# A change to a kernel

A Trainium2 kernel in raw Bass. Each change is traced through the code before it is run; then its result is given, and at the end why.

## The inputs

From the reference program:

~~~python
kernel_name = 'mk_vit_tower_d1_tok_img768_r4_37714f'
~~~

The reference program's inputs, by name, type and shape:

~~~text
x: float32 [64, 3, 112, 112]
L0_tok_ln1_g: float32 [3840]
L0_tok_ln1_b: float32 [3840]
L0_tok_w1: float32 [3840, 192]
L0_tok_b1: float32 [192]
L0_tok_ln2_g: float32 [960]
L0_tok_ln2_b: float32 [960]
L0_tok_w2: float32 [960, 192]
L0_tok_b2: float32 [192]
L0_attn_ln_g: float32 [192]
L0_attn_ln_b: float32 [192]
L0_attn_qw: float32 [192, 192]
L0_attn_qb: float32 [192]
L0_attn_kw: float32 [192, 192]
L0_attn_kb: float32 [192]
L0_attn_vw: float32 [192, 192]
L0_attn_vb: float32 [192]
L0_attn_inw: float32 [576, 192]
L0_attn_inb: float32 [576]
L0_attn_mow: float32 [192, 192]
L0_attn_mob: float32 [192]
L0_attn_ow: float32 [192, 192]
L0_attn_ob: float32 [192]
L0_ffn_norm1_w: float32 [192]
L0_ffn_norm1_b: float32 [192]
L0_ffn_qkv_w: float32 [576, 192]
L0_ffn_qkv_b: float32 [576]
L0_ffn_proj_w: float32 [192, 192]
L0_ffn_proj_b: float32 [192]
L0_ffn_norm2_w: float32 [192]
L0_ffn_norm2_b: float32 [192]
L0_ffn_w_gate: float32 [192, 8]
L0_ffn_W1: float32 [8, 192, 768]
L0_ffn_b1: float32 [8, 768]
L0_ffn_W2: float32 [8, 768, 192]
L0_ffn_b2: float32 [8, 192]
~~~

## The kernel

This version passes the check below. Parts that the changes do not touch are left out, as marked.

~~~python
from contextlib import ExitStack
import concourse.bass as bass
from concourse import mybir
F32 = mybir.dt.float32
BF16 = mybir.dt.bfloat16
I32 = mybir.dt.int32
U32 = mybir.dt.uint32
ALU = mybir.AluOpType
ACT = mybir.ActivationFunctionType
X = mybir.AxisListType.X
P = 128
B = 64
G = 7
T = G * G
D = 192
H2 = D // 2
EPS = 1e-5
CELL = 16
NC = 8
CH = 3
KC = CELL * CELL * CH // P
PATCH = 5 * CELL * CELL * CH
WAVE = PATCH // 4
NA = 7 * B
NB = 6 * B
WH = 6
WHD = D // WH
NWT = 11
ORDER = (0, 1, 2, 3, 4, 8, 9, 10, 5, 6, 7)
GELUS = ((48, 66), (0, 22), (22, 42), (42, 48))
POS = 66
FRONT = 0
STAT = 34
AH = 12
AHD = D // AH
NP = B // 2
E = 8
HID = 768
HC = HID // P
LOW = D - P
W1C = HID + HID // 2
ROWS = 128
NT = (2 * B * T + E * (ROWS - 1)) // ROWS
R = B * T + ROWS
DX = D + 1
NROW = E * R + ROWS
FAR = 1 << 20
TT = (T + 1) // 2
PIECES = [(q, lo, hi) for lo, hi in ((0, T - 1), (T - 1, T)) for q in range(2)]
UNIT_AT = [(1, 2, 16), (2, 1, 16), (3, 0, 32)]
C_ID = 0
C_MK = C_ID + P
C_INV = C_MK + 10
C_SIX = C_INV + 4
C_KM = C_SIX + 2
C_NH = C_KM + 6
C_EPS = C_NH + 2
C_EI = C_EPS + 2
C_VAL = C_EI + E
C_ER = C_VAL + 2
C_J = C_ER + E
C_L8 = C_J + NT
C_TRI = C_L8 + E * E
C_ROW = C_TRI + P
C_SW = C_ROW + 2 * NP
C_SC = C_SW + 6 * STAT
NCONST = C_SC + 2
def run_slots(eng, n, depth, slot, unroll=2, start=0, stop=None):
    def at(t, k, u, full):
        def item(lag):
            if not full and not 0 <= t - lag < n:
                return None
            return (t - lag, (u - lag) % unroll, k + (u - lag) // unroll)
        return item
    first = -(-(depth - 1) // unroll)
    last = n // unroll
    for t in range(start, first * unroll if stop is None else stop):
        slot(at(t, t // unroll, t % unroll, False))
    if stop is not None:
        return
    with eng.Fori(first, last) as k:
        for u in range(unroll):
            slot(at(unroll * k + u, k, u, True))
    for t in range(last * unroll, n + depth - 1):
        slot(at(t, t // unroll, t % unroll, False))
class Windows:
    def __init__(self, nc, ctx, sb, sem, A, const, ones, xnT, wqkv, colg, mowT, owT, hall, base_d, pe1, pt1, pp, s):
        self.A = A
        self.mowR = sb("mowR", [P, H2])
        self.nc, self.const, self.ones, self.xnT, self.wqkv, self.colg, self.mowT, self.owT = nc, const, ones, xnT, wqkv, colg, mowT, owT
        self.hall, self.base_d, self.pe1, self.pt1, self.pp, self.s = hall, base_d, pe1, pt1, pp, s
# ... lines 92 to 118 left out
        def add_up(item):
            if not item(0):
                return
            i = item(0)[0]
            if not isinstance(i, int) or i < NWT - 1:
                pool.wait_ge(self.w_prod, i + 2)
            if not isinstance(i, int) or i > 0:
                pool.wait_ge(self.o_T, i)
            pool.wait_ge(self.w_pv, i + 1)
            nc.gpsimd.tensor_tensor(self.ob[:], self.pv[:, :, 0], self.pv[:, :, 1], ALU.add)
            pool.drain()
            nc.gpsimd.tensor_tensor(self.ob[:], self.ob[:], self.pv[:, :, 2], ALU.add).then_inc(self.w_o, 1)
# ... lines 131 to 134 left out
        pe1, pt1, pp, stg = self.pe1, self.pt1, self.pp, self.stg
# ... lines 136 to 183 left out
    def stage(self, act, i, u):
        if isinstance(i, int) and i < 2:
            act.wait_ge(self.s["tok_mm"], 25)
        else:
            act.wait_ge(self.stg_used, i - 1)
        for h in range(2):
            src = self.xnT[:, h, FRONT + 6 * ORDER[i]:FRONT + 6 * ORDER[i] + 6, :].rearrange("p (w s) b -> p s w b", s=3)
            last = self.nc.scalar.activation(self.stg[0:H2, u, h].rearrange("p s (w b) -> p s w b", w=2), src, ACT.Copy)
        last.then_inc(self.stg_set, 1)
    def scalar(self, act, begin):
        nc = self.nc
        pe1, pt1, pp, gall, colg = self.pe1, self.pt1, self.pp, self.gall, self.colg
        def gelu(n):
            act.drain()
            part = gall[:, :, GELUS[n][0]:GELUS[n][1]].rearrange("p h t b -> p h (t b)")
            nc.scalar.activation(part, part, ACT.Gelu).then_inc(self.gelu_set, 1)
        def qkv(i, u, s):
            if s == 0 and not (isinstance(i, int) and i < 2):
                act.wait_ge(self.qkv_free, i - 1)
            act.wait_ge(self.qkv_mm, 3 * i + s + 1)
            b = 2 * ((u + s) % 2)
            y = pp if isinstance(i, int) and i == 0 and s == 1 else pe1[:, b:b + 2]
            nc.scalar.activation(self.qkv[:, u, s].rearrange("p (n f) -> p n f", n=2), y[:, :, 0:288], ACT.Copy).then_inc(self.qkv_out, 1)
# ... lines 207 to 241 left out
    def set_ones_row(self, dve):
        self.nc.vector.memset(self.stg[H2:H2 + 1, :, 1].rearrange("p u s n -> p u (s n)"), 1.0).then_inc(self.ones_row, 1)
    def pool_tokens(self, dve, src, dst, n):
        v, xnT = self.nc.vector, self.xnT
        out = xnT[:, :, dst:dst + n, :]
        x = [xnT[:, :, src + q:src + q + 3 * n - 2:3, :] for q in range(3)]
        v.tensor_tensor(out, x[0], x[1], ALU.add)
        dve.drain()
        v.tensor_tensor(out, out, x[2], ALU.add)
        dve.drain()
        v.tensor_scalar(out, out, 1 / 3, None, ALU.mult)
# ... lines 253 to 306 left out
    def sync(self, sp, bs_st, heads):
# ... lines 308 to 311 left out
        rows = self.base_d.rearrange("t (i q) d -> q t i d", q=2)
        for q in range(2):
            sp.dma_start(self.hall[q * B:q * B + T], rows[q, 0:T]).then_inc(self.s["base_ld"], 16)
            sp.dma_start(self.hall[q * B + T:(q + 1) * B], rows[q, 0:B - T]).then_inc(self.s["base_ld"], 16)
        sp.wait_ge(self.s["fold_out"], 2)
        sp.dma_start(self.accT[H2:H2 + 1, 1], self.ones[0:NP]).then_inc(self.acc_row, 16)
        sp.wait_ge(self.so_out, NWT)
        heads.load_weights(sp)
class Heads:
    def __init__(self, nc, ctx, sb, sem, A, const, ones, colg, x2, kbd, hall, wins, xs_d, yy_d, out, pe1, pt1, pp, s):
        self.nc, self.A, self.const, self.ones, self.colg, self.x2, self.kbd, self.hall = nc, A, const, ones, colg, x2, kbd, hall
        self.wins, self.xs_d, self.yy_d, self.out = wins, xs_d, yy_d, out
        self.pe1, self.pt1, self.pp, self.s = pe1, pt1, pp, s
# ... lines 325 to 341 left out
        self.on = sb("on", [P, D])
        self.onT = sb("onT", [P, 2, P])
        self.xn = sb("xn", [P, 2, D])
        self.xsrc = sb("xsrc", [P, 2, 2, DX])
# ... lines 346 to 355 left out
        self.dst = sb("dst", [P, 2, 2], I32)
        self.zero = sb("zero", [P, DX])
        self.mf = sb("mf", [P, 6, NT * E])
        self.nf = sb("nf", [P, 4, E])
        self.wqk = sb("wqk", [P, 2, 3 * D])
        self.wproj = sb("wproj", [P, 2, D])
        self.wgate = sb("wgate", [P, 2, E])
        self.n2 = sb("n2", [P, 2, 2])
        self.gates = sb("gates", [P, NP, 2])
        self.egs = sb("egs", [P, NP])
        self.rn = sb("rn", [P, NP, 2])
        self.meta = sb("meta", [1, 3, NT], I32)
        self.w1s = sb("w1s", [P, E, W1C])
        self.w2s = sb("w2s", [P, E, HC * D])
        self.b1s = sb("b1s", [P, E, HC])
        self.b2s = sb("b2s", [P, E, D])
        self.xdum = sb("xdum", [P, 2])
        self.yixs = sb("yixs", [P, NT], I32)
        self.yix = sb("yix", [P, 2], I32)
        self.yl = x2[:].rearrange("p (a i k) d -> p a i k d", a=4, i=4)
        self.a_var, self.a_r, self.a_x, self.a_xh, self.a_T, self.a_xT = sem("a_var"), sem("a_r"), sem("a_x"), sem("a_xh"), sem("a_T"), sem("a_xT")
        self.a_kk, self.a_qkv, self.a_q, self.a_v, self.a_k, self.b_s, self.b_sub = sem("a_kk"), sem("a_qkv"), sem("a_q"), sem("a_v"), sem("a_k"), sem("b_s"), sem("b_sub")
        self.b_ex, self.b_pT, self.b_pTo, self.b_pv, self.b_on = sem("b_ex"), sem("b_pT"), sem("b_pTo"), sem("b_pv"), sem("b_on")
        self.c_T, self.c_out, self.c_proj, self.c_var, self.c_r = sem("c_T"), sem("c_out"), sem("c_proj"), sem("c_var"), sem("c_r")
        self.c_x, self.c_nT, self.d_out, self.d_lg, self.d_oh = sem("c_x"), sem("c_nT"), sem("d_out"), sem("d_lg"), sem("d_oh")
        self.d_rank, self.d_eg, self.d_dst, self.d_src = sem("d_rank"), sem("d_eg"), sem("d_dst"), sem("d_src")
        self.pad_set, self.mix_mm, self.mix_out, self.hw_ld, self.init, self.tot, self.meta_set = sem("pad_set"), sem("mix_mm"), sem("mix_out"), sem("hw_ld"), sem("init"), sem("tot"), sem("meta_set")
        self.zero_st, self.e_T, self.e_xT, self.e_h, self.e_g = sem("zero_st"), sem("e_T"), sem("e_xT"), sem("e_h"), sem("e_g")
        self.e_y, self.e_out, self.y_free, self.dum_set = sem("e_y"), sem("e_out"), sem("y_free"), sem("dum_set")
        self.o_st, self.res_set, self.d_lgo, self.xs_used, self.o_set = sem("o_st"), sem("res_set"), sem("d_lgo"), sem("xs_used"), sem("o_set")
        self.scat = [sem("scat0"), sem("scat1")]
        self.e_w = [sem("e_w0"), sem("e_w1")]
        self.ew_ld, self.e_wc, self.y2_set = sem("ew_ld"), sem("e_wc"), sem("y2_set")
        self.e_st = [sem("e_st0"), sem("e_st1")]
        self.y_ld = [sem(f"y_ld{n}") for n in range(4)]
    def store(self, eng, n, q):
        eng.wait_ge(self.o_set, n + 1)
        for half, lo, hi in PIECES:
            if half == q:
                dst = self.out.rearrange("(i q) t d -> q t i d", q=2)[q, lo:hi, 4 * n:4 * n + 4]
                eng.dma_start(dst, self.hall[q * B + lo:q * B + hi, 4 * n:4 * n + 4]).then_inc(self.o_st, 16)
    def area(self, g):
        bank = self.pt1[:, 1] if g % 2 == 0 else self.pe1[:, 3]
        return bank[:, 0:2 * D].rearrange("p (i d) -> p i d", i=2)
    def mix(self, pe, pieces):
        mm, accT, owT = self.nc.tensor.matmul, self.wins.accT, self.wins.owT
        for g in pieces:
            if g >= 2:
                pe.wait_ge(self.mix_out, g - 1)
            for n in range(2):
                mm(self.area(g)[:, n], accT[0:H2, 0, 2 * g + n], owT[0:H2, 0], start=True, stop=False)
                last = mm(self.area(g)[:, n], accT[:, 1, 2 * g + n], owT[:, 1], start=False, stop=True)
            last.then_inc(self.mix_mm, 1)
    def mixed(self, dve, pieces):
        for g in pieces:
            dve.wait_ge(self.mix_mm, g + 1)
            rows = self.hall[:, 2 * g:2 * g + 2]
            self.nc.vector.tensor_tensor(rows, rows, self.area(g), ALU.add).then_inc(self.mix_out, 1)
    def zero_tails(self, eng, experts):
        for e in experts:
            at = eng.value_load(self.meta[0:1, 2, e:e + 1], min_val=0, max_val=E * R - ROWS)
            eng.dma_start(self.xs_d[bass.ds(at, ROWS)], self.zero[:]).then_inc(self.zero_st, 16)
    def pads(self, pool):
        for t in (self.wqk, self.wproj, self.wgate):
            pool.drain()
            self.nc.gpsimd.memset(t[H2:P].rearrange("p a f -> p (a f)"), 0.0).then_inc(self.pad_set, 1)
        pool.drain()
    def gpsimd(self, pool):
# ... lines 424 to 428 left out
        eps, mhalf = self.const[:, C_EPS:C_EPS + 1], self.const[:, C_NH:C_NH + 1]
        def slot(item):
# ... lines 431 to 436 left out
            if a or c:
                lo, n = (0 if a else 1), (2 if a and c else 1)
                r = st[:, 4 + lo:4 + lo + n]
                g.tensor_tensor(r, st[:, 1 + 2 * lo:2 + 2 * lo + 2 * (n - 1):2], self.const[:, C_EPS:C_EPS + n], ALU.add)
                pool.drain()
                g.tensor_tensor(r, r, self.const[:, C_NH:C_NH + n], ALU.pow)
                pool.drain()
            if a:
# ... lines 445 to 447 left out
                pool.drain()
                g.tensor_tensor(st[:, 6:7], st[:, 6:7], eps, ALU.add)
                pool.drain()
                g.tensor_tensor(st[:, 6:7], st[:, 6:7], mhalf, ALU.pow).then_inc(self.a_r, 1)
            if c:
                g.tensor_copy(st[:, 8:9], st[:, 5:6])
                g.tensor_scalar(st[:, 9:10], st[:, 2:3], st[:, 5:6], -1.0, ALU.mult, ALU.mult)
                pool.drain()
                g.tensor_copy(self.rn[:, bass.ds(c[0], 1), :].rearrange("p o k -> p (o k)"), st[:, 8:10]).then_inc(self.c_r, 1)
            if d:
                i, u, _ = d
                pool.wait_ge(self.d_src, i + 1)
                pool.wait_ge(self.d_dst, i + 1)
                g.tensor_copy(self.xsrc[:, u, :, D:DX], self.const[:, C_ROW:C_ROW + 2 * NP].rearrange("p (i k) -> p i k", k=2)[:, bass.ds(i, 1), :].rearrange("p o k -> p k o"))
                pool.drain()
                for k in range(2):
                    g.indirect_dma_start(self.xs_d[:, :], bass.IndirectOffsetOnAxis(ap=self.dst[:, u, k:k + 1], axis=0),
                                         self.xsrc[:, u, k], None, bounds_check=E * R - 1, oob_is_err=False).then_inc(self.scat[u], 16)
            else:
                pool.drain()
        run_slots(pool, NP, 9, slot)
        for n in range(0, NP, 8):
            g.tensor_tensor(self.hall[:, n:n + 8], self.hall[:, n:n + 8], self.x2[:, n:n + 8], ALU.add).then_inc(self.res_set, 1)
        pool.drain()
        held = self.xdum[:, 0:1], self.xdum[:, 1:2]
        def expert(item):
            if (a := item(4)):
                i, u, h = a
                pool.drain()
                pool.wait_ge(self.e_out, i + 1)
                pool.wait_ge(self.e_st[u], 16 * h)
                g.tensor_tensor(held[0], held[1], held[1], ALU.add)
                g.tensor_copy(self.yix[:, u:u + 1], self.yixs[:, bass.ds(i, 1)])
                pool.drain()
                g.indirect_dma_start(self.yy_d[:, :], bass.IndirectOffsetOnAxis(ap=self.yix[:, u:u + 1], axis=0),
                                     self.ys[:, u], None, bounds_check=2 * NP * P - 1, oob_is_err=False).then_inc(self.e_st[u], 16)
            if (b := item(1)):
                i, u, h = b
                pool.drain()
                pool.wait_ge(self.e_w[u], 16 * h + 16)
                g.tensor_tensor(held[0], held[1], held[1], ALU.add)
                g.tensor_copy(self.yixs[:, bass.ds(i, 1)], self.xs[:, u, D:DX]).then_inc(self.xs_used, 1)
        pool.wait_ge(self.dum_set, 1)
        run_slots(pool, NT, 5, expert)
    def clear(self, pool):
        g = self.nc.gpsimd
        def put(t, value):
            g.memset(t, value)
            pool.drain()
        pool.drain()
        put(self.pm[:], 0.0)
        put(self.vbd[:], 0.0)
        put(self.vbd[0:T, :, :, AHD:AHD + 1], 1.0)
        put(self.vbd[B:B + T, :, :, 2 * AHD + 1:2 * AHD + 2], 1.0)
        put(self.acc[:], 0.0)
        g.tensor_copy(self.acc[0:1], self.const[0:1, C_ER:C_ER + E])
        pool.drain()
        for t in (self.xT2, self.onT, self.qT, self.xnT2):
            put(t[H2:P].rearrange("p a n -> p (a n)"), 0.0)
        put(self.kbd[H2:P].rearrange("p m h g t -> p (m h g t)"), 0.0)
        put(self.zero[:], 0.0)
        put(self.xT2[H2:H2 + 1, 1], 1.0)
        put(self.onT[H2:H2 + 1, 1], 1.0)
        put(self.zero[:, D:DX], float(FAR))
        pool.drain().then_inc(self.init, 2)
    def vector(self, dve):
        nc, v, st, const, hall, x2 = self.nc, self.nc.vector, self.st, self.const, self.hall, self.x2
        pe1, pp = self.pe1, self.pp
# ... lines 516 to 522 left out
        def row(t, i):
            return t[:, bass.ds(i, 1), :].rearrange("p o d -> p (o d)")
        def slot(item):
# ... lines 526 to 562 left out
            if n0 is not None:
                dve.wait_ge(self.a_r, n0 + 1)
                v.tensor_scalar(row(x2, n0), row(hall, n0), st[:, 0:1], st[:, 4:5], ALU.subtract, ALU.mult).then_inc(self.a_x, 1)
                if isinstance(n0, int) and n0 < 5:
                    self.mixed(dve, [3 * n0 + 1, 3 * n0 + 2] if n0 else [2, 3])
            if n7 is not None:
                u, h = item(7)[1:]
                dve.wait_ge(self.d_rank, n7 + 1)
                t = self.t8
                v.tensor_tensor(t[:, 1:3], self.oh[:], self.pt1[:, 1:2, 0:E].to_broadcast([P, 2, E]), ALU.mult)
                v.tensor_tensor(self.acc[:], self.acc[:], self.ohs[:], ALU.add)
            dve.drain()
            if n7 is not None:
                v.tensor_reduce(self.df[:], t[:, 1:3], X, ALU.add)
            if n6 is not None:
                v.tensor_tensor(self.oh[:], const[:, C_EI:C_EI + E].unsqueeze(1).to_broadcast([P, 2, E]),
                                self.idx[:].unsqueeze(2).to_broadcast([P, 2, E]), ALU.is_equal)
            dve.drain()
            if n7 is not None:
                dve.wait_ge(self.scat[u], 32 * h)
                v.tensor_scalar(self.dst[:, u], self.df[:], const[:, C_VAL + 1:C_VAL + 2], None, ALU.add).then_inc(self.d_dst, 1)
            if n6 is not None:
                v.tensor_tensor(self.ohs[:], self.oh[:, 0], self.oh[:, 1], ALU.add).then_inc(self.d_oh, 1)
            if n3 is not None:
                dve.wait_ge(self.c_r, n3)
                dve.wait_ge(self.c_proj, n3 + 1)
                v.tensor_tensor(row(x2, n3), row(x2, n3), pe1[:, 2, 256:256 + D], ALU.add)
                dve.drain()
                v.bn_stats(self.bn[:, 1], row(x2, n3))
                dve.drain()
                v.bn_aggr(st[:, 2:4], self.bn[:, 1]).then_inc(self.c_var, 1)
            o = pp[:, 1, 256:256 + AH * (AHD + 1)].rearrange("p (h d) -> p h d", h=AH)
            if n2 is not None:
# ... lines 596 to 599 left out
                v.tensor_tensor(self.on[:].rearrange("p (h d) -> p h d", h=AH), o[:, :, 0:AHD],
                                self.mx2[:].unsqueeze(2).to_broadcast([P, AH, AHD]), ALU.mult).then_inc(self.b_on, 1)
            if isinstance(n0, int) and 0 < n0 < 5:
                self.mixed(dve, [3 * n0 + 3])
        run_slots(dve, NP, 8, slot)
        dve.drain().then_inc(self.tot, 1)
        dve.wait_ge(self.tot, 2)
        nf, mf = self.nf, self.mf
        cnt, cnt256, nt, cum = (nf[:, n] for n in range(4))
        ge = mf[:, 0].rearrange("p (j e) -> p j e", e=E)
        js, ers = const[:, C_J:C_J + NT], const[:, C_ER:C_ER + E]
        v.tensor_tensor(cnt, pe1[:, 3, 0:E], ers, ALU.subtract)
        dve.drain()
        v.tensor_scalar(cnt256, cnt, 1 / ROWS, None, ALU.mult)
        dve.drain()
        ng = NT // 2
        gt = mf[:, 1, 0:E * ng].rearrange("p (e m) -> p e m", e=E)
        v.tensor_tensor(gt, cnt256.unsqueeze(2).to_broadcast([P, E, ng]), js[:, 0:ng].unsqueeze(1).to_broadcast([P, E, ng]), ALU.is_gt)
        dve.drain()
        v.tensor_reduce(nt, gt, X, ALU.add)
        dve.drain()
        pr = mf[:, 2, 0:E * E].rearrange("p (e f) -> p e f", e=E)
        v.tensor_tensor(pr, const[:, C_L8:C_L8 + E * E].rearrange("p (e f) -> p e f", e=E), nt.unsqueeze(1).to_broadcast([P, E, E]), ALU.mult)
        dve.drain()
        v.tensor_reduce(cum, pr, X, ALU.add)
        dve.drain()
        v.tensor_tensor(ge, js.unsqueeze(2).to_broadcast([P, NT, E]), cum.unsqueeze(1).to_broadcast([P, NT, E]), ALU.is_ge)
        dve.drain()
        te, tl = mf[:, 3, 0:NT], mf[:, 4, 0:NT]
        v.tensor_reduce(te, ge, X, ALU.add)
        v.tensor_tensor(mf[:, 5].rearrange("p (j e) -> p j e", e=E), ge, nt.unsqueeze(1).to_broadcast([P, NT, E]), ALU.mult)
        dve.drain()
        v.tensor_reduce(tl, mf[:, 5].rearrange("p (j e) -> p j e", e=E), X, ALU.add)
        dve.drain()
        v.tensor_tensor(tl, js, tl, ALU.subtract)
        dve.drain()
        v.tensor_scalar(tl, tl, float(ROWS), None, ALU.mult)
        dve.drain()
        v.scalar_tensor_tensor(tl, te, float(R), tl, ALU.mult, ALU.add)
        dve.drain()
        v.tensor_scalar(self.meta[:, 0], te[0:1], float(E - 1), None, ALU.min)
        v.tensor_scalar(self.meta[:, 1], tl[0:1], float(E * R), None, ALU.min)
        v.tensor_tensor(self.meta[:, 2, 0:E], cnt[0:1], ers[0:1], ALU.add)
        dve.drain().then_inc(self.meta_set, 1)
        dve.wait_ge(self.d_eg, NP)
        g1, g2 = self.gates[:, :, 0], self.gates[:, :, 1]
        v.tensor_scalar(g1, self.egs[:], 1.0, None, ALU.add)
        dve.drain()
        v.reciprocal(g1, g1)
        dve.drain()
        v.tensor_tensor(g2, g1, self.egs[:], ALU.mult)
        for n in range(2):
            dve.wait_ge(self.scat[n], 16 * NP)
        v.memset(self.xdum[:], 0.0).then_inc(self.dum_set, 1)
        dve.wait_ge(self.ew_ld, 16 * 4)
        def expert(item):
            if (a := item(1)):
                i, u, h = a
                e = dve.value_load(self.meta[0:1, 0, bass.ds(i, 1)], min_val=0, max_val=E - 1)
                dve.wait_ge(self.e_g, 2 * i + 2)
                v.tensor_copy(self.b1[:, u], self.b1s[:, bass.ds(e, 1), :].rearrange("p o c -> p (o c)"))
                v.tensor_copy(self.w1[:, u], self.w1s[:, bass.ds(e, 1), :].rearrange("p o f -> p (o f)"))
                dve.drain().then_inc(self.e_wc, 1)
            if (c := item(3)):
                i, u, h = c
                e = dve.value_load(self.meta[0:1, 0, bass.ds(i, 1)], min_val=0, max_val=E - 1)
                dve.wait_ge(self.e_y, i + 1)
                dve.wait_ge(self.e_st[u], 16 * h)
                v.tensor_tensor(self.ys[:, u], pp[:, u, 0:D], self.b2s[:, bass.ds(e, 1), :].rearrange("p o d -> p (o d)"), ALU.add).then_inc(self.e_out, 1)
                dve.drain().then_inc(self.y_free, 1)
        run_slots(dve, NT, 5, expert)
        dve.wait_ge(self.res_set, NP // 8)
        for n in range(NP // 4):
            dve.wait_ge(self.y_ld[n % 4], 32 * (n // 4) + 32)
            for i in range(4):
                m = 4 * n + i
                v.scalar_tensor_tensor(hall[:, m], self.yl[:, n % 4, i, 0], self.gates[:, m, 0:1], hall[:, m], ALU.mult, ALU.add)
            dve.drain()
            dve.wait_ge(self.y2_set, n + 1)
            v.tensor_tensor(hall[:, 4 * n:4 * n + 4], hall[:, 4 * n:4 * n + 4], self.yl[:, n % 4, :, 1], ALU.add).then_inc(self.o_set, 1)
    def scalar(self, act):
        nc, f, pe1, pt1, pp, colg = self.nc, self.nc.scalar.activation, self.pe1, self.pt1, self.pp, self.colg
        act.wait_ge(self.init, 2)
        def row(t, i):
            return t[:, bass.ds(i, 1), :].rearrange("p o d -> p (o d)")
        def col(i, k):
            return self.rn[:, bass.ds(i, 1), k:k + 1].rearrange("p o k -> p (o k)")
        def slot(item):
            n0, n1, n2, n3, n4, n5, n6, n7 = (item(lag) and item(lag)[0] for lag in (0, 1, 2, 3, 4, 5, 6, 7))
            if n2 is not None:
                act.wait_ge(self.b_sub, n2 + 1)
# ... lines 691 to 703 left out
            if n2 is not None:
                for k, (lo, hi) in enumerate(((4, 6), (0, 4))):
                    act.wait_ge(self.b_pT, 2 * n2 + k + 1)
                    f(self.pT[:, lo:hi].rearrange("p h n -> p (h n)"), pe1[:, k, 0:(hi - lo) * P], ACT.Copy).then_inc(self.b_pTo, 1)
            if n0 is not None:
                act.wait_ge(self.a_x, n0 + 1)
                f(self.xh2[:], self.x2[:, bass.ds(n0, 1), :].rearrange("p o d -> p (o d)"), ACT.Copy, scale=self.st[:, 6:7]).then_inc(self.a_xh, 1)
            if n4 is not None:
                act.wait_ge(self.c_r, n4 + 1)
                f(self.xn[:, item(4)[1]], row(self.x2, n4), ACT.Identity, bias=col(n4, 1), scale=col(n4, 0)).then_inc(self.c_x, 1)
            if n0 is not None:
                act.wait_ge(self.a_T, n0 + 1)
# ... lines 716 to 723 left out
                        last = f(self.vbd[e * B:e * B + T, m, :, e * (AHD + 1):e * (AHD + 1) + AHD], src, ACT.Copy)
                last.then_inc(self.a_v, 1)
            if n6 is not None:
                u = item(6)[1]
                act.wait_ge(self.d_oh, n6 + 1)
                m8 = self.m8[:, u]
                f(self.egs[:, bass.ds(n6, 1)], m8[:, 0:1], ACT.Exp, bias=m8[:, 1:2], scale=-1.0).then_inc(self.d_eg, 1)
            if n7 is not None:
                u, h = item(7)[1:]
                act.wait_ge(self.scat[u], 32 * h)
                f(self.xsrc[:, u, :, 0:D], self.x2[:, bass.ds(n7, 1), :].to_broadcast([P, 2, D]), ACT.Identity, bias=col(n7, 1), scale=col(n7, 0)).then_inc(self.d_src, 1)
        run_slots(act, NP, 8, slot)
        act.wait_ge(self.meta_set, 1)
        self.zero_tails(act, range(1, E, 2))
        def expert(item):
            if not (b := item(1)):
                return
            i, u, h = b
            act.wait_ge(self.e_T, i + 3)
            for h in range(2):
                last = f(self.xsT[:, h], pt1[:, u, h * ROWS:(h + 1) * ROWS], ACT.Identity, bias=self.n2[:, h, 1:2], scale=self.n2[:, h, 0:1])
            last.then_inc(self.e_xT, 1)
        def hidden(item, part):
            if not (b := item(2)):
                return
            i, u, h = b
            if part == 0:
                act.wait_ge(self.e_wc, i + 1)
                act.wait_ge(self.y_free, i + 1)
                act.wait_ge(self.e_h, i + 1)
            for c in range(3 * part, 3 * part + 3):
                last = f(self.hT[:, u, c], pe1[:, 2 * u + c % 2, (c // 2) * ROWS:(c // 2 + 1) * ROWS], ACT.Gelu, bias=self.b1[:, u, c:c + 1])
            last.then_inc(self.e_g, 1)
        def both(item):
            hidden(item, 0)
            expert(item)
            hidden(item, 1)
# ... lines 761 to 770 left out
    def tensor(self, pe):
        nc, mm, T_, pe1, pt1, pp = self.nc, self.nc.tensor.matmul, self.nc.tensor.transpose, self.pe1, self.pt1, self.pp
        ident, const = self.const[:, C_ID:C_ID + P], self.const
# ... lines 774 to 778 left out
        def slot(item):
# ... lines 780 to 788 left out
            if n7 is not None:
                pe.wait_ge(self.d_oh, n7 + 1)
                pe.wait_ge(self.d_dst, n7)
                mm(pt1[:, 1, 0:E], self.ones[:], self.acc[:], start=True, stop=False)
                mm(pt1[:, 1, 0:E], const[:, C_TRI:C_TRI + P], self.ohs[:], start=False, stop=True).then_inc(self.d_rank, 1)
# ... lines 794 to 863 left out
        mm(pe1[:, 3, 0:E], self.ones[:], self.acc[:], start=True, stop=True).then_inc(self.tot, 1)
        pe.wait_ge(self.meta_set, 1)
        def expert(item):
            if (b := item(2)):
                i, u, h = b
                pe.wait_ge(self.e_xT, i + 1)
                pe.wait_ge(self.e_wc, i + 1)
                def chunk(n):
                    return pe1[:, 2 * u + n % 2, (n // 2) * ROWS:(n // 2 + 1) * ROWS]
                for n in range(HC):
                    mm(chunk(n), self.w1[:, u, n * P:(n + 1) * P], self.xsT[:, n % 2], start=(n < 2), stop=False, skip_group_check=True)
                for n in range(HC):
                    r = slice(LOW, P) if n % 2 == 0 else slice(0, LOW)
                    last = mm(chunk(n), self.w1[r, u, HID + (n // 2) * P:HID + (n // 2 + 1) * P], self.xsT[r, 1 - n % 2], start=False, stop=True, skip_group_check=True)
                last.then_inc(self.e_h, 1)
            if (a := item(1)):
                i, u, h = a
                pe.wait_ge(self.e_w[u], 16 * h + 16)
                T_(pt1[:, u, 0:ROWS], self.xs[:, u, 0:P], ident)
                T_(pt1[:, u, ROWS:2 * ROWS], self.xs[:, u, LOW:D], ident).then_inc(self.e_T, 1)
            if (c := item(3)):
                i, u, h = c
                e = pe.value_load(self.meta[0:1, 0, bass.ds(i, 1)], min_val=0, max_val=E - 1)
                pe.wait_ge(self.e_g, 2 * i + 6)
                pe.wait_ge(self.y_free, i + 1)
                for n in range(HC):
                    last = mm(pp[:, u, 0:D], self.hT[:, u, n], self.w2s[:, bass.ds(e, 1), n * D:(n + 1) * D].rearrange("p o d -> p (o d)"), start=(n == 0), stop=(n == HC - 1))
                last.then_inc(self.e_y, 1)
        pe.wait_ge(self.ew_ld, 16 * 4)
        run_slots(pe, NT, 5, expert)
    def load_weights(self, sp):
        A = self.A
        sp.wait_ge(self.pad_set, 3)
        for dst, src in ((self.wqk[0:H2], A["qkvT"]), (self.wqk[H2:H2 + 1, 1], A["qkvb"]), (self.wproj[0:H2], A["projT"]),
                         (self.wproj[H2:H2 + 1, 1], A["projb"]), (self.wgate[0:H2], A["wgate"]), (self.n2[:], A["n2"])):
            sp.dma_start(dst, src).then_inc(self.hw_ld, 16)
    def sync(self, sp):
        A, hall = self.A, self.hall
        sp.wait_ge(self.init, 2)
        sp.dma_start(self.xs_d[E * R:E * R + ROWS], self.zero[:]).then_inc(self.zero_st, 16)
        pad = self.yy_d.rearrange("(p i k) d -> p (i k) d", i=NP, k=2)[T:B]
        sp.dma_start(pad, self.zero[0:B - T, 0:D].unsqueeze(1).to_broadcast([B - T, 2 * NP, D])).then_inc(self.zero_st, 16)
        sp.wait_ge(self.mix_mm, NP // 2)
        for dst, src in ((self.w1s[:], A["W1"].rearrange("e p f -> p e f")), (self.w2s[:], A["W2"].rearrange("e p c d -> p e (c d)")),
                         (self.b1s[:], A["b1"].rearrange("e p c -> p e c")),
                         (self.b2s[:].rearrange("p e d -> p (e d)"), A["b2"].rearrange("e d -> (e d)").unsqueeze(0).to_broadcast([P, E * D]))):
            sp.dma_start(dst, src).then_inc(self.ew_ld, 16)
        sp.wait_ge(self.meta_set, 1)
        self.zero_tails(sp, range(0, E, 2))
        for n in range(2):
            sp.wait_ge(self.scat[n], 16 * NP)
        sp.wait_ge(self.zero_st, 16 * (E + 2))
        sp.wait_ge(self.d_eg, NP)
        def slot(item):
            i, u, h = item(0)
            at = sp.value_load(self.meta[0:1, 1, bass.ds(i, 1)], min_val=0, max_val=E * R)
            sp.wait_ge(self.e_T, i + 1)
            sp.wait_ge(self.xs_used, i + 1)
            sp.dma_start(self.xs[:, u], self.xs_d[bass.ds(at, ROWS)]).then_inc(self.e_w[u], 16)
        run_slots(sp, NT, 1, slot)
        sp.wait_ge(self.dum_set, 1)
        for n in range(2):
            sp.wait_ge(self.e_st[n], (NT + 1 - n) // 2 * 16)
        def load(n):
            for lo, hi in ((0, B + T - 1), (B + T - 1, B + T)):
                src = self.yy_d.rearrange("(p i k) d -> p i k d", i=NP, k=2)[lo:hi, 4 * n:4 * n + 4]
                sp.dma_start(self.yl[lo:hi, n % 4], src).then_inc(self.y_ld[n % 4], 16)
        for n in range(4):
            load(n)
# ... lines 933 to 937 left out
def build(nc, A, out):
    ctx = ExitStack()
    with ctx:
        def sem(name):
            return ctx.enter_context(nc.semaphore(name))
        def ps(name, shape):
            return ctx.enter_context(nc.psum_tensor(name, shape, F32))
        def sb(name, shape, dt=F32, to=None):
            return (to or ctx).enter_context(nc.sbuf_tensor(name, shape, dt))
        def dram(name, shape, dt=F32):
            return nc.dram_tensor(name, shape, dt, kind="Internal").ap()
# ... lines 949 to 951 left out
        const = sb("const", [P, NCONST])
# ... lines 953 to 957 left out
        x2 = sb("x2", [P, NP, D], to=e2)
# ... lines 959 to 996 left out
        pe1 = ps("pe1", [P, 4, 512])
# ... lines 998 to 1014 left out
        NTOK = 25
        s = {"xh_out": xh_out, "tok_mm": tok_mm, "fold_out": fold_out, "tok_free": tok_free, "ow_ld": sem("ow_ld"), "base_ld": sem("base_ld"), "bs_set": bs_set}
        hall = sb("hall", [P, NP, D])
# ... lines 1018 to 1022 left out
        def tile_of(r, pos):
            if pos == 3:
                return "last", 6, 14 * r + 6, 7
            i, j = (0, pos) if pos < 3 else (1, pos - 4)
            return i, 2 * j, 14 * r + 7 * i + 2 * j, 1
        eps_col = const[:, C_EPS:C_EPS + 1]
        def minus_half(n):
            return const[:, C_NH:C_NH + n]
        def back(r, pos, lag):
            if pos >= lag:
                return r, pos - lag
            return None if isinstance(r, int) and r == 0 else (r - 1, pos + 7 - lag)
        def number(tile):
            return 7 * tile[0] + tile[1]
        def is_last(tile):
            return isinstance(tile[0], int) and tile == (3, 3)
        def tiles(eng, slot, lags, hook):
# ... lines 1040 to 1044 left out
            for pos in range(4 + lags):
                if pos == 5:
                    hook()
                def at(lag, pos=pos):
                    tile = back(3, pos, lag)
                    return tile if tile[0] < 3 or tile[1] < 4 else None
                slot(at)
        @block.sync
        def _(sp):
# ... lines 1054 to 1058 left out
            def load_x(i, b):
                if b < 2:
                    sp.dma_start(xm[:, b].rearrange("p a c n -> p a (c n)"), A["xm"][bass.ds(i, 2)].rearrange("a p f -> p a f")).then_inc(x_ld[b], 16)
                else:
                    sp.dma_start(x6[:].rearrange("p a c n -> p (a c n)"), A["x6"][bass.ds(i, 1)].rearrange("a p f -> p (a f)")).then_inc(x_ld[2], 16)
            def load_raw(i, b):
                if b < 2:
                    for src, f0, f1 in (("xwa", 0, 8 * NA), ("xwb", 8 * NA, 8 * NA + 8 * NB)):
                        sp.dma_start(raw[:, f0:f1].rearrange("p (a f) -> p a f", a=2), A[src][bass.ds(i, 2)].rearrange("a p f -> p a f")).then_inc(raw_ld, 16)
                else:
                    for f0, f1 in ((0, 2048), (2048, 3072)):
                        sp.dma_start(raw[:, f0:f1], A["xw6"][bass.ds(i, 1), :, f0:f1].rearrange("a p f -> p (a f)")).then_inc(raw_ld, 16)
            load_x(0, 0)
            for dst, src in ((w2[:], A["w2"]), (trow[:], A["tok_b"]), (colg[:], A["cols"])):
# ... lines 1073 to 1080 left out
            def pair(r):
                sp.wait_ge(wave_set, 3 * r + 2)
                load_raw(2 * r + 1, 1)
                sp.wait_ge(wave_set, 3 * r + 3)
                load_raw(2 * r + 2, 0)
                sp.wait_ge(tok_mm, 7 * r + 3)
                load_x(2 * r + 2, 0)
                sp.wait_ge(tok_mm, 7 * r + 4)
                load_x(r + 1, 2)
                sp.wait_ge(wave_set, 3 * r + 4)
                load_raw(r + 1, 2)
# ... lines 1092 to 1104 left out
        def _(act):
            def squares(u, b, loads, a):
                act.wait_ge(x_ld[b], loads)
                act.wait_ge(sq_free, 2 * u + a + 1)
                src = xm[:, b, a].rearrange("p c n -> p (c n)") if b < 2 else x6[:, 2 * a:2 * a + 2].rearrange("p q c n -> p (q c n)")
                nc.scalar.activation(sqt[:, 0:src.shape[1]], src, ACT.Square).then_inc(sq_half, 1)
                if a == 1:
                    act.wait_ge(wave_set, u + 1)
                    if isinstance(u, int) and u == 0:
                        act.wait_ge(sum_mm, 1)
                    nc.scalar.activation(wsq[:, b] if b < 2 else wsq6[:], wv[:, 1 - b] if b < 2 else wv6[:], ACT.Square).then_inc(wsq_set, 1)
            def store(tile):
                _, _, t0, dt = tile_of(*tile)
                k = tile[1] % 4
                if dt == 1:
                    act.dma_start(base_d[bass.ds(t0, 2)].rearrange("t b d -> (t b) d"), bs[:, k]).then_inc(bs_st[k], 16)
                else:
                    for q in range(2):
                        act.dma_start(base_d[bass.ds(t0 + q * dt, 1)].rearrange("t b d -> (t b) d"),
                                      bs[q * B:(q + 1) * B, k]).then_inc(bs_st[k], 16)
            def put_T(tile):
                n = number(tile)
                _, _, t0, dt = tile_of(*tile)
                act.wait_ge(xh_T, n + 1)
                for h in range(2):
                    src = pt1[0:H2, tile[1] % 2, h * P:(h + 1) * P].rearrange("p (t b) -> p t b", t=2)
                    for q in range(1 if dt == 1 else 2):
                        dst = xnT[:, h, bass.ds(FRONT + t0 + q * dt, 3 - dt if dt == 1 else 1), :]
                        last = nc.scalar.activation(dst, src if dt == 1 else src[:, q:q + 1, :], ACT.Identity,
                                                    bias=colg[:, h, 1:2], scale=colg[:, h, 0:1])
                last.then_inc(xh_out, 1)
            def stats(idx, b):
                act.wait_ge(stat_mm, idx + 1)
                nc.scalar.activation(rs[0:STAT, b], pp[0:STAT, 0, 0:NB], ACT.Copy)
                nc.scalar.activation(rs[B:B + STAT, b], pp[0:STAT, 0, B:NA], ACT.Copy).then_inc(stat_out, 1)
            def fold():
                act.wait_ge(fold_mm, 1)
                for h in range(2):
                    rows = slice(0, H2 + h)
                    nc.scalar.activation(wqkv[rows, h, 0:2 * D], pp[rows, h, 0:2 * D], ACT.Copy)
                    nc.scalar.activation(wqkv[rows, h, 2 * D:3 * D], pe1[rows, 0, h * D:(h + 1) * D], ACT.Copy).then_inc(fold_out, 1)
            act.wait_ge(w_ld, 16 * 3)
            act.wait_ge(rs_set, 1)
            squares(0, 0, 16, 0)
            squares(0, 0, 16, 1)
            squares(1, 2, 16, 0)
            def slot(at):
                if (tile := at(0)):
                    r, pos = tile
# ... lines 1154 to 1184 left out
        def _(pool):
# ... lines 1186 to 1203 left out
            def root(n, k):
                pool.wait_ge(var_set, n + 1)
                nc.gpsimd.tensor_tensor(st1[:, k, 12:14], st1[:, k, 4:6], minus_half(2), ALU.pow).then_inc(var_r, 1)
# ... lines 1207 to 1223 left out
            add_squares(0, 0, 1)
            def slot(at):
                if (tile := at(0)):
                    r, pos = tile
# ... lines 1228 to 1246 left out
        def _(dve):
# ... lines 1248 to 1269 left out
            def waves(u, b):
# ... lines 1271 to 1282 left out
                dve.drain().then_inc(wave_set, 1)
            def slot(at):
                t0, t1, t2 = at(0), at(1), at(2)
                if t0:
# ... lines 1287 to 1369 left out
        def _(pe):
# ... lines 1371 to 1377 left out
            def sums2():
                pe.wait_ge(w_ld, 16 * 3)
                for n in range(8):
                    k = 64 if n == 7 else P
                    last = mm(pp[0:2, 1, 0:D], gb[0:k, :, 30 + n], w2[0:k, n], start=(n == 0), stop=(n == 7))
                last.then_inc(sum_mm, 1)
            def biases():
                pe.wait_ge(sums_set, 1)
                row = [ident[0:2, n:n + 1].to_broadcast([2, P]) for n in range(2)]
                mm(pp[:, 0, 256:256 + D], row[1], sums[:, 0], start=True, stop=False)
                mm(pp[:, 0, 256:256 + D], row[1], sums[:, 1], start=False, stop=False)
                for n in range(2):
                    mm(pp[:, 0, 256:256 + D], ones[0:1, :], trow[0:1, n], start=False, stop=(n == 1))
                mm(pp[:, 1, 0:D], row[0], sums[:, 0], start=True, stop=True)
                mm(pp[:, 1, 256:256 + D], row[0], sums[:, 1], start=True, stop=True).then_inc(bias_mm, 1)
# ... lines 1393 to 1407 left out
            def tokens(n, b, j0, k, unit, parts="mw", late=False):
                y = pe1[:, k]
                def cell(q, c):
                    if b == 2:
                        return x6[:, q, c]
                    n0 = (j0 + q % 2) * B
                    return xm[:, b, q // 2, c, n0:n0 + P]
                def cell_squares(q):
                    if b == 2:
                        return sq6[:, q]
                    n0 = (j0 + q % 2) * B
                    return sqs[:, b, q // 2, n0:n0 + P]
                def wave(rows, col, q):
                    if b == 2:
                        return col[:, q * P:(q + 1) * P]
                    n0 = (q // 2) * NA + (j0 + q % 2) * B if q < 4 else 2 * NA + (q - 4) * NB + j0 * B
                    return rows[:, 1 - b, n0:n0 + P]
                def unit_stats():
                    u, idx = unit[0], unit[2]
                    pe.wait_ge(sqs_set, u + 1)
                    pe.wait_ge(wsq_set, u + 1)
                    out, w = pp[0:STAT, 0], const[:, C_SW:C_SC].rearrange("p (a m) -> p a m", m=STAT)
                    for a in range(2):
                        mm(out[:, 0:NA], w[:, a], sqs[:, b, a], start=(a == 0), stop=False, skip_group_check=True)
                    for a in range(2):
                        mm(out[:, 0:NA], w[:, 2 + a], wsq[:, b, a * NA:(a + 1) * NA], start=False, stop=False, skip_group_check=True)
                    for a in range(2):
                        last = mm(out[:, 0:NB], w[:, 4 + a], wsq[:, b, 2 * NA + a * NB:2 * NA + (a + 1) * NB], start=False, stop=(a == 1), skip_group_check=True)
                    last.then_inc(stat_mm, 1)
# ... lines 1437 to 1470 left out
            def transpose(tile):
                n = number(tile)
                pe.wait_ge(xh_set, n + 1)
                older = back(tile[0], tile[1], (1, 3, 2, 2, 2, 2, 2)[tile[1]])
                if older:
                    pe.wait_ge(xh_out, number(older) + 1)
                for h in range(2):
                    last = nc.tensor.transpose(pt1[0:H2, tile[1] % 2, h * P:(h + 1) * P],
                                               xh[:, tile[1] % 4, h * H2:(h + 1) * H2], ident)
                last.then_inc(xh_T, 1)
            def slot(at):
                if (tile := at(0)):
                    r, pos = tile
# ... lines 1484 to 1513 left out
    rows = np.ascontiguousarray(m.transpose(0, 2, 3, 1, 4))
# ... lines 1515 to 1530 left out
    def main_rows(a):
        n = a.shape[1]
        a = a.reshape(16, 16, 5, CH, n)
        out = []
        for s in (1, 2, 3, 4, 0):
            t = a[:, :, s]
            if s == 0:
                t = np.roll(t, (8, 8), (0, 1))
            t = t.reshape(2, 8, 2, 4, 2, CH, n).transpose(0, 2, 1, 3, 4, 5, 6)
            out.append(t.reshape(P, KC, n))
        return np.ascontiguousarray(np.stack(out, 1))
# ... lines 1542 to 1562 left out
    def halves(a):
        return np.ascontiguousarray(a.reshape(2, H2, -1).transpose(1, 0, 2))
# ... lines 1565 to 1623 left out
def kernel(**inputs):
    import numpy as np
    import concourse.bacc as bacc
    from concourse.bass_utils import run_bass_kernel_spmd
    nc = bacc.Bacc("TRN2", target_bir_lowering=False, num_devices=1)
    arrays = lay_out(inputs)
    aps = {n: nc.dram_tensor(f"in_{n}", a.shape, mybir.dt.from_np(a.dtype), kind="ExternalInput").ap() for n, a in arrays.items()}
    out = nc.dram_tensor("out", (B, T, D), F32, kind="ExternalOutput").ap()
    build(nc, aps, out)
    r = run_bass_kernel_spmd(nc, [{f"in_{n}": a for n, a in arrays.items()}], core_ids=[0])
    return r.results[0]["out"]
~~~

## The check

Each version is built for the chip and then run in the instruction-level simulator with its race detector on. The run must end, and the outputs must be finite and agree with the reference within bounds. A version can fail by a data race, a semaphore race, a deadlock, NaN or inf, wrong values, a read of memory that it has not written, or a refusal by the build. The simulator fills memory that was never written with NaN and refuses most reads of bytes that still belong to an earlier tile. The race detector takes semaphore waits and drains, with what follows from them, as order. Queue order serves between TensorE's matmuls and transposes, except in the row-tile case below; on another engine it does not order a compute instruction's write after an earlier compute instruction's read, whatever the distance. It also counts as data races, when nothing orders them, two engines on one PSUM bank and 32-partition quadrant, reads included; two matmuls from different row tiles of one tiling mode into one bank and quadrant; and two Pool instructions in which different Q7 cores both read or both write the same 16 partitions, the cores being counted from each operand's start partition. A wait on an engine's compute instruction covers its earlier compute instructions. Most reads of SBUF or PSUM bytes last written under another tensor's name are refused, padding included.

## Change 1, to the kernel above

~~~diff
--- before.py
+++ after.py
@@ -370,6 +370,7 @@
         self.b1s = sb("b1s", [P, E, HC])
         self.b2s = sb("b2s", [P, E, D])
         self.xdum = sb("xdum", [P, 2])
+        self.scr = sb("scr", [P, 9])
         self.yixs = sb("yixs", [P, NT], I32)
         self.yix = sb("yix", [P, 2], I32)
         self.yl = x2[:].rearrange("p (a i k) d -> p a i k d", a=4, i=4)
@@ -380,6 +381,7 @@
         self.c_x, self.c_nT, self.d_out, self.d_lg, self.d_oh = sem("c_x"), sem("c_nT"), sem("d_out"), sem("d_lg"), sem("d_oh")
         self.d_rank, self.d_eg, self.d_dst, self.d_src = sem("d_rank"), sem("d_eg"), sem("d_dst"), sem("d_src")
         self.pad_set, self.mix_mm, self.mix_out, self.hw_ld, self.init, self.tot, self.meta_set = sem("pad_set"), sem("mix_mm"), sem("mix_out"), sem("hw_ld"), sem("init"), sem("tot"), sem("meta_set")
+        self.tails = sem("tails")
         self.zero_st, self.e_T, self.e_xT, self.e_h, self.e_g = sem("zero_st"), sem("e_T"), sem("e_xT"), sem("e_h"), sem("e_g")
         self.e_y, self.e_out, self.y_free, self.dum_set = sem("e_y"), sem("e_out"), sem("y_free"), sem("dum_set")
         self.o_st, self.res_set, self.d_lgo, self.xs_used, self.o_set = sem("o_st"), sem("res_set"), sem("d_lgo"), sem("xs_used"), sem("o_set")
@@ -458,17 +460,17 @@
                 i, u, _ = d
                 pool.wait_ge(self.d_src, i + 1)
                 pool.wait_ge(self.d_dst, i + 1)
-                g.tensor_copy(self.xsrc[:, u, :, D:DX], self.const[:, C_ROW:C_ROW + 2 * NP].rearrange("p (i k) -> p i k", k=2)[:, bass.ds(i, 1), :].rearrange("p o k -> p k o"))
-                pool.drain()
+                at = i % 8 if isinstance(i, int) else u
+                g.tensor_tensor(self.scr[:, at:at + 1], eps, eps, ALU.add)
                 for k in range(2):
                     g.indirect_dma_start(self.xs_d[:, :], bass.IndirectOffsetOnAxis(ap=self.dst[:, u, k:k + 1], axis=0),
                                          self.xsrc[:, u, k], None, bounds_check=E * R - 1, oob_is_err=False).then_inc(self.scat[u], 16)
             else:
                 pool.drain()
         run_slots(pool, NP, 9, slot)
-        for n in range(0, NP, 8):
-            g.tensor_tensor(self.hall[:, n:n + 8], self.hall[:, n:n + 8], self.x2[:, n:n + 8], ALU.add).then_inc(self.res_set, 1)
         pool.drain()
+        for lo, hi in ((0, 2), (NT // 2, NP)):
+            g.tensor_tensor(self.hall[:, lo:hi], self.hall[:, lo:hi], self.x2[:, lo:hi], ALU.add)
         held = self.xdum[:, 0:1], self.xdum[:, 1:2]
         def expert(item):
             if (a := item(4)):
@@ -487,8 +489,12 @@
                 pool.wait_ge(self.e_w[u], 16 * h + 16)
                 g.tensor_tensor(held[0], held[1], held[1], ALU.add)
                 g.tensor_copy(self.yixs[:, bass.ds(i, 1)], self.xs[:, u, D:DX]).then_inc(self.xs_used, 1)
+                if (r := item(0)) and not isinstance(r[0], int) and r[1] == 0:
+                    rows = [t[:, bass.ds(r[2], 1), :].rearrange("p o d -> p (o d)") for t in (self.hall, self.x2)]
+                    g.tensor_tensor(rows[0], rows[0], rows[1], ALU.add)
         pool.wait_ge(self.dum_set, 1)
         run_slots(pool, NT, 5, expert)
+        pool.drain().then_inc(self.res_set, 1)
     def clear(self, pool):
         g = self.nc.gpsimd
         def put(t, value):
@@ -580,6 +586,7 @@
             dve.drain()
             if n7 is not None:
                 dve.wait_ge(self.scat[u], 32 * h)
+                v.tensor_copy(self.xsrc[:, u, :, D:DX], const[:, C_ROW:C_ROW + 2 * NP].rearrange("p (i k) -> p i k", k=2)[:, bass.ds(n7, 1), :].rearrange("p o k -> p k o"))
                 v.tensor_scalar(self.dst[:, u], self.df[:], const[:, C_VAL + 1:C_VAL + 2], None, ALU.add).then_inc(self.d_dst, 1)
             if n6 is not None:
                 v.tensor_tensor(self.ohs[:], self.oh[:, 0], self.oh[:, 1], ALU.add).then_inc(self.d_oh, 1)
@@ -609,6 +616,7 @@
         ge = mf[:, 0].rearrange("p (j e) -> p j e", e=E)
         js, ers = const[:, C_J:C_J + NT], const[:, C_ER:C_ER + E]
         v.tensor_tensor(cnt, pe1[:, 3, 0:E], ers, ALU.subtract)
+        v.tensor_copy(self.meta[:, 2, 0:E], pe1[0:1, 3, 0:E]).then_inc(self.tails, 1)
         dve.drain()
         v.tensor_scalar(cnt256, cnt, 1 / ROWS, None, ALU.mult)
         dve.drain()
@@ -639,7 +647,6 @@
         dve.drain()
         v.tensor_scalar(self.meta[:, 0], te[0:1], float(E - 1), None, ALU.min)
         v.tensor_scalar(self.meta[:, 1], tl[0:1], float(E * R), None, ALU.min)
-        v.tensor_tensor(self.meta[:, 2, 0:E], cnt[0:1], ers[0:1], ALU.add)
         dve.drain().then_inc(self.meta_set, 1)
         dve.wait_ge(self.d_eg, NP)
         g1, g2 = self.gates[:, :, 0], self.gates[:, :, 1]
@@ -668,7 +675,7 @@
                 v.tensor_tensor(self.ys[:, u], pp[:, u, 0:D], self.b2s[:, bass.ds(e, 1), :].rearrange("p o d -> p (o d)"), ALU.add).then_inc(self.e_out, 1)
                 dve.drain().then_inc(self.y_free, 1)
         run_slots(dve, NT, 5, expert)
-        dve.wait_ge(self.res_set, NP // 8)
+        dve.wait_ge(self.res_set, 1)
         for n in range(NP // 4):
             dve.wait_ge(self.y_ld[n % 4], 32 * (n // 4) + 32)
             for i in range(4):
@@ -733,7 +740,8 @@
                 act.wait_ge(self.scat[u], 32 * h)
                 f(self.xsrc[:, u, :, 0:D], self.x2[:, bass.ds(n7, 1), :].to_broadcast([P, 2, D]), ACT.Identity, bias=col(n7, 1), scale=col(n7, 0)).then_inc(self.d_src, 1)
         run_slots(act, NP, 8, slot)
-        act.wait_ge(self.meta_set, 1)
+        f(self.scr[:, 8:9], self.const[:, C_EPS:C_EPS + 1], ACT.Gelu)
+        act.wait_ge(self.tails, 1)
         self.zero_tails(act, range(1, E, 2))
         def expert(item):
             if not (b := item(1)):
@@ -908,8 +916,9 @@
                          (self.b1s[:], A["b1"].rearrange("e p c -> p e c")),
                          (self.b2s[:].rearrange("p e d -> p (e d)"), A["b2"].rearrange("e d -> (e d)").unsqueeze(0).to_broadcast([P, E * D]))):
             sp.dma_start(dst, src).then_inc(self.ew_ld, 16)
+        sp.wait_ge(self.tails, 1)
+        self.zero_tails(sp, range(0, E, 2))
         sp.wait_ge(self.meta_set, 1)
-        self.zero_tails(sp, range(0, E, 2))
         for n in range(2):
             sp.wait_ge(self.scat[n], 16 * NP)
         sp.wait_ge(self.zero_st, 16 * (E + 2))
~~~

### Trace

1. Hunks in diff order.
 - New tile `scr` [P, 9] F32 and semaphore `tails`.
 - Pool scatter slot: the copy into `xsrc[:, u, :, D:DX]` and the drain after it go. A `tensor_tensor` into a `scr` column takes their place.
 - Pool residual: four 8-row adds become adds of rows 0:2 and `NT // 2`:NP, placed after the drain. The other rows move into the `expert` loop, and `res_set` becomes one increment on a final drain.
 - DVE n7: a new copy into `xsrc[..., D:DX]`.
 - DVE tail: `meta[:, 2, 0:E]` is copied from `pe1[0:1, 3, 0:E]` with `tails` += 1, and the later add is removed.
 - DVE final wait: `res_set` 4 becomes 1.
 - ACT: a Gelu into `scr[:, 8:9]`, and the wait becomes `tails`.
 - SP: `zero_tails` moves ahead of `meta_set`, behind `tails`.

2. `scr`. It adds 36 bytes per partition. The total cannot be formed from the printed lines and the growth is small. One more semaphore is taken; the total count is not printed. No instruction reads `scr`, so unwritten bytes cannot be read. Pool writes columns 0 to 7 and ACT column 8, which are disjoint.

3. Pool writes of `scr`. `run_slots(pool, 32, 9, slot)` gives first = 4, last = 16, with `d = item(8)` (its assignment is left out; depth 9 agrees). Loop trips cover t = 8..31, i = 0..23, with column u. Static slots t = 32..39 cover i = 24..31, columns 0..7. Does column 0 at t = 30 meet column 0 at t = 32? At t = 31 item `a` is row 31, so the `a or c` block drains between them. Within the loop `a` is present every trip, so each rewrite of a column has a drain before it. The operand `eps` is only read. Closed.

4. The scatter without its drain. Formerly Pool itself wrote `xsrc[..., D:DX]`, so the drain had work to do. Now the sources are ACT (`0:D`, `d_src`) and DVE (`D:DX` and `dst`, `d_dst`). Pool still executes `pool.wait_ge(self.d_src, i + 1)` and `pool.wait_ge(self.d_dst, i + 1)` before both indirect DMAs. The DVE copy sits before the `tensor_scalar` that increments `d_dst`, and a wait on a compute instruction covers earlier compute instructions of its engine. The bytes are ready on arrival.

5. Did that drain also separate Pool's `st` traffic? The last accesses of a slot are the `pow` on `st[:, 6:7]` and the copy reading `st[:, 8:10]`. The next slot's first printed write is `r` = `st[:, 4:6]`, which overlaps neither. The drain right after it precedes any new write of columns 6, 8 or 9. Reads of column 5 by the `c` block are followed by that block's own drain. In the final slots, where neither `a` nor `c` runs, nothing writes `st`. Lines 431 to 436 and 445 to 447 are left out, so nothing is claimed about them.

6. DVE's write of `xsrc[:, u, :, D:DX]` against the scatter still reading slot u. It follows `dve.wait_ge(self.scat[u], 32 * h)`. For i = 0, h = 0 no scatter has used the slot. For i = 2, h = 1 the value 32 means both DMAs of row 0. For i = 31, u = 1, h = 15 the value 480 means fifteen rows of two DMAs. The Trainium skill's DMA page says only the full 16 per DMA means the data landed; increments for row i itself need `d_dst` for i, so none can fill the count early. Shapes are [P, 2, 1] on both sides, as Pool had. ACT writes only `0:D`. Closed.

7. Residual coverage. NT = (6272 + 1016) // 128 = 56, so `NT // 2` = 28. `run_slots(pool, 56, 5, expert)` has first = 2, last = 28, so k = 2..27. At u = 0, `item(0)` is (2k, 0, k): `r[0]` is symbolic and `r[2]` is k. In static slots `r[0]` is an int and the branch is skipped. Rows added are 0, 1; 2..27; 28..31, each once. `item(1)` always exists in the loop, so the nested branch is emitted.

8. Are `hall` and `x2` settled when Pool adds? Pool has waited for `d_dst` = 32 in the scatter loop. DVE's last `x2` update, n3 = 31, is at t = 34 and the last `d_dst` at t = 38. The `mixed` writes and reads of `hall` rows are earlier still. All precede, and ACT's slots only read `x2`.

9. `yl` is a view of `x2`, and SP loads into it late. Could it overwrite a row Pool has yet to read? SP waits `e_st[n]` >= 28 * 16 for both slots. Pool's last add, k = 27, is at t = 54. The next `a` branch, at t = 55, starts with `pool.drain()` before scatter 51, and scatters 52 to 55 come later still. SP needs all of them, so the reads are finished before any load.

10. `res_set`. The only printed wait is DVE's, now 1, on `pool.drain().then_inc(self.res_set, 1)`. Pool reaches it after `e_out` = 56 for its last scatter; DVE gives that before the wait. No cycle forms. DVE's `hall` accesses then follow the drained Pool writes.

11. The static adds now come after the drain and have none behind them. The first item in slot t = 1 drains before `held` is touched, and the bytes differ from `xdum` anyway. Nothing else touches those `hall` rows.

12. `meta[:, 2]`. Formerly it was (total - ers) + ers, whole numbers far below 2^24, so the direct value is equal. The source is PSUM [1, 8] fp32 and the destination SBUF I32 [1, 8]; VectorE may read PSUM and the output cast existed before. The read of bank 3 follows `tot` >= 2. PE rewrites `pe1` only after `meta_set`, which a later DVE drain gives. No other engine's access to that bank is printed in between.

13. Early `zero_tails`. SP and ACT `value_load` row 2 of `meta` after `tails` = 1, attached to the very copy that writes it. DVE then writes rows 0 and 1, different bytes. SP's loads of row 1 still follow `meta_set`. Could a tail DMA meet a scatter in `xs_d`? Rows begin at e * R + count, behind that expert's rows, and end by (e + 1) * R since count <= 3136 = R - 128. `meta_set` gave no order with the scatters either, so disjoint rows are what carried it, and they are unchanged. `zero_st` still totals 16 * 10.

14. ACT after losing `meta_set`. Its printed `expert` part waits `e_T` from PE, which itself waits `meta_set`, and `hidden` waits `e_wc`. No row 0 or 1 of `meta` is loaded by printed ACT lines; 761 to 770 are left out. The Gelu input is a loaded constant and its output is unread.

15. Weighing: no fault was found in the printed lines. The riskiest new access is Pool's reading of `x2` inside the expert loop against the `yl` loads; the drain before the last scatters together with SP's `e_st` waits closes it. Next is the `xsrc` column write, closed by the `scat[u]` wait. The forecast is that the version passes, with the omitted `st` and ACT lines as remaining doubt.

Verdict before the run: it passes the check (chance of passing: 87 in 100).

### Result

The version passed the check. It also gave the right result on a Trainium2 chip.

## Why change 1 passed

A near version failed with a data race:

~~~text
RaceCondition: Single-core race (core 0)
WRITE(x2) without proper synchronization with prior op READ(x2) which is Pool instruction #1003, but this WRITE is only synchronized with Pool instructions through #1001. The current op is SDMA packets on HWDGE queue of SP (qSPDynamicHW) engines 0,1,2,3,4,5,6,7,8,9,10,11,12,13,14,15 (#128 on engine 0).
Prior Instruction I-2677 :  PL TensorTensor out=[dt.float32@hall_set:[[6144, 128], [1, 384]]] in=[dt.float32@hall_set:[[6144, 128], [1, 384]], dt.float32@x2_set:[[6144, 128], [1, 384]]] op=AluOpType.add 
[cut]
~~~

From that version to this one:

~~~diff
--- before.py
+++ after.py
@@ -371,5 +371,5 @@
         self.b2s = sb("b2s", [P, E, D])
         self.xdum = sb("xdum", [P, 2])
-        self.scr = sb("scr", [P, 1])
+        self.scr = sb("scr", [P, 9])
         self.yixs = sb("yixs", [P, NT], I32)
         self.yix = sb("yix", [P, 2], I32)
@@ -461,4 +461,6 @@
                 pool.wait_ge(self.d_src, i + 1)
                 pool.wait_ge(self.d_dst, i + 1)
+                at = i % 8 if isinstance(i, int) else u
+                g.tensor_tensor(self.scr[:, at:at + 1], eps, eps, ALU.add)
                 for k in range(2):
                     g.indirect_dma_start(self.xs_d[:, :], bass.IndirectOffsetOnAxis(ap=self.dst[:, u, k:k + 1], axis=0),
@@ -468,4 +470,6 @@
         run_slots(pool, NP, 9, slot)
         pool.drain()
+        for lo, hi in ((0, 2), (NT // 2, NP)):
+            g.tensor_tensor(self.hall[:, lo:hi], self.hall[:, lo:hi], self.x2[:, lo:hi], ALU.add)
         held = self.xdum[:, 0:1], self.xdum[:, 1:2]
         def expert(item):
@@ -491,6 +495,4 @@
         pool.wait_ge(self.dum_set, 1)
         run_slots(pool, NT, 5, expert)
-        for lo, hi in ((0, 2), (NT // 2, NP)):
-            g.tensor_tensor(self.hall[:, lo:hi], self.hall[:, lo:hi], self.x2[:, lo:hi], ALU.add)
         pool.drain().then_inc(self.res_set, 1)
     def clear(self, pool):
@@ -739,5 +741,5 @@
                 f(self.xsrc[:, u, :, 0:D], self.x2[:, bass.ds(n7, 1), :].to_broadcast([P, 2, D]), ACT.Identity, bias=col(n7, 1), scale=col(n7, 0)).then_inc(self.d_src, 1)
         run_slots(act, NP, 8, slot)
-        f(self.scr[:], self.const[:, C_EPS:C_EPS + 1], ACT.Gelu)
+        f(self.scr[:, 8:9], self.const[:, C_EPS:C_EPS + 1], ACT.Gelu)
         act.wait_ge(self.tails, 1)
         self.zero_tails(act, range(1, E, 2))
~~~

The weakest place is the residual add on Pool, which reads `self.x2`. `self.yl` is a view of the same bytes, and SP's `load(n)` overwrites them. SP's latest order after Pool before those loads comes from `sp.wait_ge(self.e_st[n], (NT + 1 - n) // 2 * 16)`: 448 on each semaphore, met only when all 56 scatters have landed. That covers a Pool read only if a wait that covers the read or an explicit drain, and then a scatter, follow it.

In the near version the adds of rows 0:2 and 28:32 stood after `run_slots(pool, NT, 5, expert)`, behind the last scatter. The message shows an SP DMA writing `x2` against a Pool TensorTensor reading it, #1003, with order only through #1001. Its width of 384 is two rows of 192, which fits rows 0:2; a row added in the loop would be 192 wide, and 28:32 would be 768. The later `res_set` holds DVE, not SP.

Here those adds precede the expert loop; `pool.drain()` in slot t = 1 and every scatter that `e_st` counts come after them. The loop adds end at t = 54, and the `pool.drain()` at t = 55 precedes scatter 51. The deciding rule, that semaphore waits and drains make the order, is the check's; the message bears it out. The version also gave the right result on the chip.

The trace in hindsight. Step 9 decided it: the `yl` alias, the 28 * 16 waits and the drain before scatter 51 all recount correctly. It names only the loop adds. Step 11 names the drain in slot t = 1 but never tests the static adds' `x2` reads, the near version's fault; the same chain closes them.

Step 11 is false in "Nothing else touches those `hall` rows": DVE later rewrites every `hall` row and the stores read them, after `res_set`.

Step 3 tests column 0 at t = 30 and 32 but not column 1 at t = 31 and 33. The `c` block's drains lie between, since `c` follows `c_var`; its lag is left out. Step 13's row starts rest on the left-out contents of `C_ER`. The pass settles both doubts for the simulator only.

Step 13 is also false in "`meta_set` gave no order with the scatters either". DVE gives `meta_set` after its own waits on `scat[u]`, which reach 480 on each semaphore, so it followed the scatters of rows 0 to 29, and `tails` still does. Only the scatters of rows 30 and 31 are unordered with the tail DMAs, and for those the disjoint rows carry it.

To carry over. When reads of a buffer are moved to another place on an engine, and a DMA later reuses that buffer under a view, check that the event the DMA's queue waits for is an increment on the last of those reads or on a later compute instruction of that engine, or is issued after a drain, or a wait that covers it, following the last of those reads.
